# A change to a kernel

A Trainium2 kernel in raw Bass for eight cores. Each change is traced through the code before it is run; then its result is given, and at the end why.

## The inputs

The reference program's inputs, by name, type and shape, before any split over the cores:

~~~text
x: float32 [16, 128, 256]
ctx_512: float32 [16, 128, 64]
L0_xattn_Wc: float32 [256, 256]
L0_xattn_bc: float32 [256]
L0_ffn_gate_w: float32 [8, 256]
L0_ffn_w1: float32 [8, 256, 176]
L0_ffn_w3: float32 [8, 256, 176]
L0_ffn_w2: float32 [8, 176, 256]
L0_ffn_sw1: float32 [256, 352]
L0_ffn_sw3: float32 [256, 352]
L0_ffn_sw2: float32 [352, 256]
L1_ffn_router_w: float32 [256, 32]
L1_ffn_router_bias: float32 [32]
L1_ffn_w_gate: float32 [32, 256, 128]
L1_ffn_w_up: float32 [32, 256, 128]
L1_ffn_w_down: float32 [32, 128, 256]
L1_ffn_sw_gate: float32 [256, 256]
L1_ffn_sw_up: float32 [256, 256]
L1_ffn_sw_down: float32 [256, 256]
L2_xattn_Wq: float32 [256, 256]
L2_xattn_Wkv_expand: float32 [512, 64]
L2_xattn_Wout: float32 [256, 256]
L2_ffn_w_gate_up: float32 [2048, 256]
L2_ffn_w_proj: float32 [256, 1024]
L3_ffn_gate_w: float32 [8, 256]
L3_ffn_gate_bias: float32 [8]
L3_ffn_shared_gw: float32 [704, 256]
L3_ffn_shared_dw: float32 [256, 352]
L3_ffn_up_w: float32 [8, 352, 256]
L3_ffn_down_w: float32 [8, 256, 176]
~~~

## The kernel

This version passes the check below. Parts that the changes do not touch are left out, as marked.

~~~python
from collections import namedtuple
from contextlib import ExitStack
import numpy as np
import concourse.bass as bass
from concourse import mybir
from concourse.alu_op_type import AluOpType as ALU
F32 = mybir.dt.float32
F32R = mybir.dt.float32r
BF16 = mybir.dt.bfloat16
ACT = mybir.ActivationFunctionType
AX = mybir.AxisListType.X
CORES = 8
P = 128
NT = 2
T = NT * P
D = 256
KD = D // P
CD = 64
UNITS = 2 * NT
# ... lines 20 to 23 left out
ROUTED_SCALE = 2.5
BANK = 512
class Attention:
    def __init__(self, name, index, d, ng, own_kv, src, to_x, stats, keys, step):
        self.name, self.index, self.d, self.ng, self.slot = name, index, d, ng, P // ng
        self.own_kv = own_kv
        self.src, self.to_x = src, to_x
        self.stats = stats
        self.keys = keys
        self.rows = 3 * d
# ... lines 34 to 36 left out
        self.unit, self.step = UNITS * index, step
ATT = {
# ... lines 39 to 43 left out
def order(ng):
    res = [("T", 0, 0), ("K", 3, 0), ("F", 0, 0), ("F", 0, 1), ("T", 1, 0), ("K", 1, 0)]
# ... lines 46 to 60 left out
def with_others(stages, others, start, every=1):
    res = []
# ... lines 63 to 66 left out
def with_quant(stages, chunks, start):
# ... lines 68 to 70 left out
    at = [start + round(j * (len(stages) - 1 - start) / n) for j in range(n)]
    res = []
# ... lines 73 to 79 left out
N_GU = KD * 2 * 8 * P
# ... lines 81 to 92 left out
EI = 176
SHARED = 2 * EI
HIDDEN = SHARED + 8 * EI
NB8 = -(-HIDDEN // P)
HPAD = NB8 * P
NB32 = 34
NBQ = 8
W_UP, W_DOWN, W_C = KD * P, 2 * KD * P, 2 * KD * P + D
class Experts:
    def __init__(self, blocks, step, w, stats, route):
        self.n, self.step, self.w, self.stats, self.route = blocks, step, w, stats, route
F0 = Experts(NB8, 0, 0, 1, 0)
F1 = Experts(NB32, NB8, NB8, 3, 1)
F2 = Experts(NBQ, NB8 + NB32, None, 5, None)
F3 = Experts(NB8, NB8 + NB32 + NBQ, NB8 + NB32, 7, 2)
FFN = {"F0": F0, "F1": F1, "F2": F2, "F3": F3}
NW = 2 * NB8 + NB32
IDLE_START, IDLE_KEYS, IDLE_ATT = 9, 3, 18
IDLE_TURN = {"F0": 13, "F1": 6, "wq": 13, "F2": 13, "F3": 6}
# ... lines 112 to 118 stand in the diff
LW_C = sum(LIN_N[k] * LIN_K[k] for k in LIN_N)
TURNS = ["wc", "F0", "F1", "wq", "wout", "F2", "F3"]
TURN_LN = {"F0": 1, "F1": 3, "wq": 4, "F2": 5, "F3": 7}
PRODUCTS = ["wc", "F0", "F1", "wq", "wout", "F3"]
ROUTER = {"F0": "gate0", "F1": "router1", "F3": "gate3"}
FIRST_TILE_EARLY = ("F1", "F3")
KEYS1_AT = 3
KEYS2_AT = 4
KEYS2_UNITS = range(KEYS2_AT + 4, KEYS2_AT + 4 + 3 * UNITS, 3)
SEMAPHORES = (
# ... lines 129 to 138 stand in the diff
QUANT_AT = {F0: (range(KEYS1_AT, KEYS1_AT + 2 * TQ_F0, 2), 0),
            F1: (range(KEYS2_UNITS[-1] + 3, KEYS2_UNITS[-1] + 3 + 4 * TQ_F1, 4), TQ_F0 + TQ_A1)}
QUANT_STEPS = (("Qa", 0), ("Qg", 2), ("Qs", 2), ("Qw", 3), ("Qk", 3), ("Qd", 4), ("Qo", 5))
def ge(eng, semaphore, value):
    if value > 0:
        eng.wait_ge(semaphore, value)
def build(nc, x, ctx, lw, bias_c, bias_r, bias_g, wb, qw, out):
    stack = ExitStack()
    with stack:
        def sb(name, shape, dt=F32, where=stack):
            return where.enter_context(nc.sbuf_tensor(name, shape, dt))
        X = sb("X", [P, NT, D])
# ... lines 151 to 153 left out
        XT = sb("XT", [P, 2, KD, T], F32R)
# ... lines 155 to 158 left out
        IDENT = sb("IDENT", [P, P])
# ... lines 160 to 167 left out
        BG = sb("BG", [P, 8])
        ST6 = sb("ST6", [P, NT, 6])
        MV = sb("MV", [P, NT, 2])
        VE = sb("VE", [P, NT])
# ... lines 172 to 178 stand in the diff
        RI = sb("RI", [P, NT])
        RD = sb("RD", [P, 2, 16])
        ON = sb("ON", [P, 2, P])
        QX = sb("QX", [P, UNITS, BANK], F32R)
        KS1 = {"A1": sb("KS1_A1", [P, UNITS, 4 * P], F32R)}
        VU = {"A1": sb("VU_A1", [P, UNITS, 4, 36])}
        WQ = sb("WQ", [P, N_GU + NBQ * D], F32R)
# ... lines 186 to 190 left out
            KS1["A0"] = sb("KS1_A0", [P, UNITS, 2 * P], F32R, first_keys)
            VU["A0"] = sb("VU_A0", [P, UNITS, 2, 34], F32, first_keys)
        KS2 = sb("KS2", [P, UNITS, 4, 2, P], F32R)
        VU["A2"] = sb("VU_A2", [P, UNITS, 8, 34])
        with ExitStack() as att_stack:
            QXT1 = sb("QXT1", [P, 2, BANK], F32R, att_stack)
            QXT2 = sb("QXT2", [P, 2, BANK], F32R, att_stack)
# ... lines 198 to 212 stand in the diff
        def step_of(idx):
            return idx if idx < F3.w else idx + NBQ
        def turn_at(name):
            return NT * TURNS.index(name)
        def turn_bank(name, t):
            return B[(6 if name in FFN else 0) + t]
        def xn_at(name):
            return NT * list(TURN_LN).index(name)
        def mm_at(name):
            return sum(1 if p in FFN else NT for p in PRODUCTS[:PRODUCTS.index(name)])
# ... lines 223 to 229 stand in the diff
            return S.wlo, idx + 1 - sum(1 for i in LOW_BY_DVE if i < idx)
        def tokens(t):
            return bass.ts(t, P)
        def slots(view, a):
# ... lines 234 to 239 left out
        def quant_stages(f, i):
            if f not in QUANT_AT:
                return []
            steps, first = QUANT_AT[f]
# ... lines 244 to 248 left out
        def _(sp):
            sp.dma_start(X[:, 0], x[0]).then_inc(S.ld_x0, 16)
            sp.dma_start(CTX[:], ctx.rearrange("b p d -> p b d")).then_inc(S.ld_c, 16)
            sp.dma_start(X[:, 1], x[1]).then_inc(S.ld_x1, 16)
            def weights(idx):
                if idx >= RAW:
                    sp.wait_ge(*low_done(idx - RAW))
                sp.dma_start(WS[:, idx % RAW], wb[idx]).then_inc(WSEM[idx % RAW], 16)
            def quant_load(c):
                ge(sp, S.q_w, c - 1)
                sp.dma_start(QA[:, c % 2], qw[:, bass.ts(c, TQ_C)]).then_inc((S.ld_q0, S.ld_q1)[c % 2], 16)
            for idx in range(RAW):
                weights(idx)
            sp.dma_start(LWRAW[:], lw).then_inc(S.ld_lw, 16)
            for dst, src in ((BC, bias_c), (BR, bias_r), (BG, bias_g)):
                n = src.shape[0]
                sp.dma_start(dst[:], src.rearrange("(a n) -> a n", a=1).to_broadcast([P, n])).then_inc(S.ld_b, 16)
            for idx in range(RAW, NW):
                weights(idx)
                if idx == FIRST_SPLIT - 1:
                    sp.wait_ge(S.lwl, 1)
                    quant_load(0)
                    quant_load(1)
                for c in range(2, N_TQ):
# ... lines 273 to 277 left out
                    elif before < BEFORE_A2:
                        after = F1.w + QUANT_AT[F1][0][before - TQ_F0 - TQ_A1] + 3 + AHEAD + RAW
                    else:
                        after = F1.w + F1.n - 1 + AHEAD + RAW
# ... lines 282 to 288 stand in the diff
        @block.gpsimd
        def _(pool):
            made = [0]
            def const(ins):
                ins.then_inc(S.const, 1)
                made[0] += 1
                pool.wait_ge(S.const, made[0])
            def identity():
                const(nc.gpsimd.memset(IDENT[:], 0.0))
                nc.gpsimd.affine_select(out=IDENT[:], in_=IDENT[:], compare_op=ALU.not_equal, fill=1.0, base=0,
                                        pattern=[[-1, P]], channel_multiplier=1).then_inc(S.ident, 1)
                const(nc.gpsimd.memset(HALF[:], -0.5))
            def causal_masks():
                for n, (held, of_query, of_key) in enumerate(((KK, 1, -1), (AO, -1, 1))):
# ... lines 303 to 305 left out
                    nc.gpsimd.affine_select(out=view, in_=view, compare_op=ALU.is_ge, fill=NEG, base=0,
                                            pattern=[[0, 4], [of_key, P]], channel_multiplier=of_query).then_inc(S.mask, 1)
# ... lines 308 to 322 left out
            def own_values_zero():
                a = ATT["A2"]
                pool.wait_ge(S.o, UNITS)
# ... lines 326 to 331 left out
            def own_keys(n):
                a, b, u, k = ATT["A2"], n // 2, n % 2, n % 2
                src, dst = heads(KK[:, b, bass.ts(u, P)], a), slots(KU[:, k], a)
                if n == 0:
                    pool.wait_ge(S.kt, 2)
                    pool.wait_ge(S.kv_mm, NT)
                    nc.gpsimd.memset(KU[:].bitcast(F32), -1.0).then_inc(S.pad, 1)
                    pool.wait_ge(S.pad, 4)
                pool.wait_ge(S.kv_out, b + 1)
                ge(pool, S.ku_t, n - 1)
                nc.gpsimd.tensor_copy(dst[:, :, :, 0:a.d], src)
                nc.gpsimd.tensor_copy(dst[:, :, :, a.d:2 * a.d], src).then_inc(S.ku_hi, 1)
                pool.wait_ge(S.ku_hi, n + 1)
                nc.gpsimd.tensor_tensor(dst[:, :, :, 2 * a.d:3 * a.d], src, dst[:, :, :, 0:a.d].bitcast(F32),
                                        ALU.subtract).then_inc(S.ku, 1)
            def query_pads(a):
                ge(pool, S.rq, a.unit)
                for n in range(UNITS):
                    last = nc.gpsimd.memset(slots(QX[:, n], a)[:, :, :, a.rows:].bitcast(F32), 0.0)
                last.then_inc(S.qpad, 1)
            def split_low(idx):
# ... lines 353 to 362 stand in the diff
                    pool.wait_ge(S.q_k, c + 1)
                    pool.wait_ge(S.q_w, c + 1)
                    nc.gpsimd.tensor_tensor(QS[:, k], QK[:, k], QW[:, k], ALU.subtract).then_inc(S.q_d, 1)
                    pool.wait_ge(S.q_d, c + 1)
                    nc.gpsimd.tensor_tensor(QK[:, k], QW[:, k], QS[:, k], ALU.add).then_inc(S.q_r, 1)
            def group_ones():
                nc.gpsimd.memset(GROUP[:], 0.0).then_inc(S.group, 1)
                for g in range(P // TQ_G):
# ... lines 371 to 380 stand in the diff
                            own_keys(KEYS2_UNITS.index(i))
            identity()
            query_pads(ATT["A0"])
            zero_keys("A0")
# ... lines 385 to 391 left out
            nc.gpsimd.tensor_tensor(LW[:, 1], LWRAW[:], LW[:, 0].bitcast(F32), ALU.subtract).then_inc(S.lwl, 1)
            pool.wait_ge(S.ld_b, 3 * 16)
            pool.wait_ge(S.qh, UNITS)
            for t in range(NT):
                nc.gpsimd.tensor_tensor(X[:, t], X[:, t], BC[:], ALU.add).then_inc(S.wcb, 1)
# ... lines 397 to 409 stand in the diff
                quant(stage, c)
                if (stage, c) == ("O", 1):
                    root(3, 0)
            root(3, 1)
            experts(F1)
            query_pads(ATT["A2"])
            for t in range(NT):
                root(4, t)
            for stage, c, _ in ORDER["A2"]:
# ... lines 419 to 424 stand in the diff
            query_pads(ATT["A3"])
            for t in range(NT):
# ... lines 427 to 433 stand in the diff
            def split_high(idx):
                act.wait_ge(WSEM[idx % RAW], 16 * (idx // RAW + 1))
                if idx >= RING:
                    act.wait_ge(S.dn, step_of(idx - RING) + 1)
                nc.scalar.copy(WH[:, idx % RING], WS[:, idx % RAW]).then_inc(S.whi, 1)
# ... lines 439 to 447 left out
            def first_silu():
                act.wait_ge(S.ones, 1)
                nc.scalar.activation(ONE_SILU[:], ONES[:], ACT.Silu)
            def high(name):
                for t in range(NT):
                    act.wait_ge(S.ln_t, turn_at(name) + t + 1)
                    nc.scalar.copy(XT[:, 0, :, tokens(t)], turn_bank(name, t)[:, 0:D].rearrange("p (c q) -> p c q", c=KD)).then_inc(S.ln_hi, 1)
            def query_high(a, xbase, n):
                b, u = n // 2, n % 2
                if n == 0:
                    act.wait_ge(S.qpad, a.index + 1)
# ... lines 459 to 461 left out
                else:
                    act.wait_ge(S.ln_out, out_at("wq") + b + 1)
                    src = AO[:, b, bass.ts(u, P)]
                nc.scalar.copy(slots(QX[:, n], a)[:, :, :, 2 * a.d:3 * a.d], heads(src, a)).then_inc(S.qhi, 1)
# ... lines 466 to 479 left out
            def attention(a, xbase=None):
# ... lines 481 to 483 left out
                for stage, n, s in ORDER[a.name]:
# ... lines 485 to 512 left out
                    if stage == "M":
                        act.wait_ge(S.mask, 2)
                        nc.scalar.copy((MQ, MK)[n][:], (KK, AO)[n][:].rearrange("p t d -> p (t d)")).then_inc(S.mask, 1)
            def exponentials(f):
                if f is F0:
                    act.wait_ge(S.re, 1)
                    nc.scalar.activation(R8[1][:], R8[0][:], ACT.Exp).then_inc(S.ep, 1)
                else:
                    act.wait_ge(S.ln_out, out_at("F1" if f is F1 else "F3") + 1)
                    n = 32 if f is F1 else 8
                    nc.scalar.activation((RT if f is F1 else R8)[0][:], LG[:, :, 0:n], ACT.Exp).then_inc(S.ep, 1)
            def own_keys(at):
                if at == 0:
                    act.wait_ge(S.kv_t, 1)
                    nc.scalar.copy(XTC[:, 0], B[6][0:CD, 0:T]).then_inc(S.kv_hi, 1)
                if at == 3:
                    a = ATT["A2"]
                    act.wait_ge(S.vu, 3)
                    for t in range(NT):
                        act.wait_ge(S.kv_mm, t + 1)
                        of_v = B[6 + t][:, D:].rearrange("p (u g j d) -> p u g j d", u=2, g=a.ng, j=4)
                        for u in range(2):
                            for g in range(a.ng):
                                c = g * (a.d + 1)
                                nc.scalar.copy(VU["A2"][:, 2 * t + u, 4 * g:4 * g + 4, c:c + a.d], of_v[:, u, g])
                        nc.scalar.copy(KK[:, t], B[6 + t][:, 0:D]).then_inc(S.kv_out, 1)
                if at + KEYS2_AT - 4 in KEYS2_UNITS:
                    n = KEYS2_UNITS.index(at + KEYS2_AT - 4)
                    act.wait_ge(S.ku_t, n + 1)
                    act.wait_ge(S.pad, 3)
                    a = ATT["A2"]
                    for g in range(a.ng):
                        row = slice(g * a.slot, (g + 1) * a.slot)
                        last = nc.scalar.copy(KS2[row, n, :, g], B[6 + n % 2][row].rearrange("p (j k) -> p j k", j=4))
                    last.then_inc(S.k2own, 1)
            def experts(f):
                def silu(i):
                    n = f.step + i
                    act.wait_ge(S.gate, n + 1)
                    ge(act, S.mul, n - 2)
# ... lines 553 to 573 stand in the diff
                    for stage, c in quant_stages(f, i):
# ... lines 575 to 582 stand in the diff
            high("wc")
# ... lines 584 to 594 stand in the diff
            high("F2")
            experts(F2)
            attention(ATT["A3"], 2 * UNITS)
            high("F3")
# ... lines 599 to 601 left out
        def _(dve):
            linked = [0]
            def link(ins):
                ins.then_inc(S.chain, 1)
                linked[0] += 1
                dve.wait_ge(S.chain, linked[0])
            def stats(k, t):
                n = NT * k + t
                nc.vector.bn_stats(ST6[:, t], X[:, t]).then_inc(S.bn, 1)
                dve.wait_ge(S.bn, n + 1)
                nc.vector.bn_aggr(MV[:, t], ST6[:, t]).then_inc(S.ag, 1)
                dve.wait_ge(S.ag, n + 1)
                nc.vector.tensor_scalar(VE[:, t:t + 1], MV[:, t, 1:2], LN_EPS, None, ALU.add).then_inc(S.ve, 1)
            def normalise(k, t, cols, signal):
                dve.wait_ge(S.rs, NT * k + t + 1)
                nc.vector.tensor_scalar(XN[:, t, cols], X[:, t, cols], MV[:, t, 0:1], RS[:, t:t + 1],
                                        ALU.subtract, ALU.mult).then_inc(signal, 1)
            def keys(name):
# ... lines 620 to 627 left out
                nc.vector.tensor_tensor(kx[:, :, 2 * a.d:3 * a.d], of_ctx, kx[:, :, 0:a.d].bitcast(F32),
                                        ALU.subtract).then_inc(S.kx, 1)
            def turn(name):
# ... lines 631 to 633 left out
                for t in range(NT):
# ... lines 635 to 637 left out
                    hi = XT[:, 0, :, tokens(t)]
                    nc.vector.tensor_tensor(XT[:, 1, :, tokens(t)], turn_bank(name, t)[:, 0:D].rearrange("p (c q) -> p c q", c=KD),
                                            hi.bitcast(F32), ALU.subtract).then_inc(S.ln_lo, 1)
            def product(name, stats_of=None):
                for t in range(NT):
                    dve.wait_ge(S.ln_mm, mm_at(name) + t + 1)
                    got = B[2 + t][:, 0:D]
# ... lines 645 to 652 left out
            def logits(f):
# ... lines 654 to 657 left out
                got = B[5][:, 0:NT * n].rearrange("p (t n) -> p t n", t=NT)
                nc.vector.tensor_scalar(LG[:, :, 0:n], got, 1.0 if f is F0 else -1.0, None, ALU.mult).then_inc(S.ln_out, 1)
                if f is F0:
                    dve.wait_ge(S.ln_out, out_at(name) + 1)
# ... lines 662 to 680 left out
            def route_of_8(f, part):
                r0, r1, r5 = R8[0][:], R8[1][:], R8[5][:]
                soft = f is F0
                if part == 0:
                    logits(f)
                    if soft:
                        of_all = LG[:, :, 0:8]
                        link(nc.vector.tensor_reduce(R1[:], of_all, AX, ALU.max))
                        nc.vector.tensor_tensor(r0, of_all, R1[:].unsqueeze(2).to_broadcast([P, NT, 8]),
                                                ALU.subtract).then_inc(S.re, 1)
                if part == 1:
                    dve.wait_ge(S.ep, f.route + 1)
                    if soft:
                        total = share(r1, 8)
                        link(nc.vector.tensor_tensor(r0, r1, total, ALU.mult))
                    else:
                        inverse_of_one_more(r0)
                        link(nc.vector.tensor_tensor(r1, r0, BG[:].unsqueeze(1).to_broadcast([P, NT, 8]), ALU.add))
                    largest(r0 if soft else r1, 2)
                if part == 2:
# ... lines 701 to 718 stand in the diff
                four = biased.rearrange("p t (g i) -> p t g i", i=4)
                if part == 0:
                    logits(f)
                if part == 1:
                    dve.wait_ge(S.ep, f.route + 1)
# ... lines 724 to 742 left out
                    link(nc.vector.tensor_scalar(masked, masked, 0.0, None, ALU.add))
                    largest(masked, 8)
                    mark(masked, biased, masked)
                if part == 5:
# ... lines 747 to 753 stand in the diff
                if a.src == "x":
                    normalise(a.stats, b, cols, S.axn)
                    src = heads(XN[:, b, cols], a)
                    nc.vector.tensor_scalar(qx[:, :, :, 0:a.d], heads(X[:, b, cols], a), MV[:, b, 0:1], RS[:, b:b + 1],
                                            ALU.subtract, ALU.mult).then_inc(S.qh, 1)
                else:
                    src = heads(AO[:, b, cols], a)
                    dve.wait_ge(S.ln_out, out_at("wq") + b + 1)
                    nc.vector.tensor_copy(qx[:, :, :, 0:a.d], src).then_inc(S.qh, 1)
                dve.wait_ge(S.qh, a.unit + n + 1)
                nc.vector.tensor_tensor(qx[:, :, :, a.d:2 * a.d], src, qx[:, :, :, 0:a.d].bitcast(F32),
                                        ALU.subtract).then_inc(S.qlo, 1)
            def quant(stage, c, bank):
                k = c % 2
                if stage == "Qs":
                    dve.wait_ge(S.q_sum, c + 1)
                    ge(dve, S.q_r, c - 1)
                    nc.vector.tensor_scalar(QS[:, k], bank[:], 1.0 / TQ_G, 1e-8, ALU.mult, ALU.max).then_inc(S.q_s, 1)
                if stage == "Qk":
# ... lines 773 to 778 left out
                    nc.vector.tensor_tensor(QK[:, k], QK[:, k], QG[:, k], ALU.mult).then_inc(S.q_k, 1)
                if stage == "Qd":
                    dve.wait_ge(S.q_k, c + 1)
                    dve.wait_ge(S.q_w, c + 1)
                    nc.vector.tensor_tensor(QS[:, k], QK[:, k], QW[:, k], ALU.subtract).then_inc(S.q_d, 1)
                    dve.wait_ge(S.q_d, c + 1)
                    nc.vector.tensor_tensor(QK[:, k], QW[:, k], QS[:, k], ALU.add).then_inc(S.q_r, 1)
            def attention(a, to_stats=None):
                dve.wait_ge(S.qpad, a.index + 1)
# ... lines 788 to 790 left out
                for stage, n, s in ORDER[a.name]:
# ... lines 792 to 801 left out
                    if stage == "O":
                        b, cols = n // 2, bass.ts(n % 2, P)
                        if a.to_x and n == 2:
                            dve.wait_ge(S.qhi, a.unit + 2)
# ... lines 806 to 808 left out
                        got = bank[:, 0:4 * a.m].rearrange("p (j g c) -> p j g c", j=4, g=a.ng)
                        rd = RD[:, n % 2, 0:4 * a.ng].rearrange("p (j g) -> p j g", j=4)
                        nc.vector.reciprocal(rd, got[:, :, :, a.d]).then_inc(S.rd, 1)
                        dve.wait_ge(S.rd, u0 + 1)
                        dst = ON[:, n % 2] if a.to_x else AO[:, b, cols]
                        done = nc.vector.tensor_tensor(heads(dst, a), got[:, :, :, 0:a.d],
                                                       rd.unsqueeze(3).to_broadcast([P, 4, a.ng, a.d]), ALU.mult)
                        if a.to_x:
                            done.then_inc(S.on, 1)
                            dve.wait_ge(S.on, on + n + 1)
                            done = nc.vector.tensor_tensor(X[:, b, cols], X[:, b, cols], ON[:, n % 2], ALU.add)
                        done.then_inc(S.o, 1)
# ... lines 821 to 825 left out
                    if stage == "W":
                        dve.wait_ge(S.whi, n + 1)
                        nc.vector.tensor_tensor(WL[:, n % RING], WS[:, n % RAW], WH[:, n % RING].bitcast(F32),
                                                ALU.subtract).then_inc(S.wlo_dve, 1)
            def own_keys():
# ... lines 831 to 898 stand in the diff
                    for t in range(NT):
# ... lines 900 to 912 stand in the diff
                        stats(to_stats, t)
            nc.vector.memset(XT[:, 0].bitcast(F32), 1.0)
            nc.vector.memset(ONES[:], 1.0).then_inc(S.ones, 1)
            for t in range(NT):
# ... lines 917 to 933 left out
            turn("F2")
            experts(F2, 6)
            attention(ATT["A3"], 7)
            turn("F3")
# ... lines 938 to 947 stand in the diff
            def keys(name, bank):
                j = key_index(name)
                pe.wait_ge(S.kx, j + 1)
                for n in range(UNITS):
                    last = nc.tensor.transpose(bank[:, tokens(n)], KX[:, tokens(n)].bitcast(F32), IDENT[:])
                last.then_inc(S.kt, 1)
            def turn(name):
                for t in range(NT):
# ... lines 956 to 960 left out
                    else:
                        a = ATT["A0" if name == "wc" else "A2"]
                        pe.wait_ge(S.o, a.unit + 2 * t + 2)
# ... lines 964 to 969 left out
            def router(name):
                n, at = LIN_N[ROUTER[name]], LIN_AT[ROUTER[name]]
                for t in range(NT):
                    res = B[5][:, bass.ts(t, n)]
                    for part in range(2):
                        pe.wait_ge((S.ln_hi, S.ln_lo)[part], turn_at(name) + t + 1)
# ... lines 976 to 982 left out
            def product(name):
                pe.wait_ge(S.lwl, 1)
                n = LIN_N[name]
                for t in range(NT):
                    pe.wait_ge(S.ln_lo, turn_at(name) + t + 1)
                    res = B[2 + t][:, 0:n]
# ... lines 989 to 997 left out
            def attention(a):
                def turned(stage, n):
# ... lines 1000 to 1044 left out
                for stage, n, s in ORDER[a.name]:
# ... lines 1046 to 1065 left out
                    elif stage == "O":
                        bank = turned("O", n)
                        pe.wait_ge(S.ot, a.unit + n + 1)
# ... lines 1069 to 1071 left out
            def own_keys(at):
                if at == 0:
                    for t in range(NT):
                        last = nc.tensor.transpose(B[6][0:CD, tokens(t)], CTX[:, t], IDENT[:])
                    last.then_inc(S.kv_t, 1)
                if at == 2:
                    pe.wait_ge(S.kv_lo, 1)
                    w = bass.ds(LIN_AT["wkv"], LIN_N["wkv"])
                    for t in range(NT):
                        three(B[6 + t][:], XTC[:, 0, tokens(t)], XTC[:, 1, tokens(t)], LW[0:CD, 0, w],
                              LW[0:CD, 1, w]).then_inc(S.kv_mm, 1)
                if at + KEYS2_AT - 3 in KEYS2_UNITS:
                    n = KEYS2_UNITS.index(at + KEYS2_AT - 3)
                    pe.wait_ge(S.ku, n + 1)
                    pe.wait_ge(S.kv_out, NT)
                    ge(pe, S.k2own, n - 1)
                    for j in range(4):
                        last = nc.tensor.transpose(B[6 + n % 2][:, tokens(j)], KU[:, n % 2, tokens(j)].bitcast(F32), IDENT[:])
                    last.then_inc(S.ku_t, 1)
            def experts(name):
                f = FFN[name]
                def gate_up(i):
                    n = f.step + i
                    if f is F2:
                        pe.wait_ge(S.q_out, N_TQ)
                    else:
                        pe.wait_ge(*low_done(f.w + i))
                        k = (f.w + i) % RING
                    ge(pe, S.mul, n - 1)
                    if i == 0 and f is not F2:
                        router(name)
                    for bank, side, signal in ((B[n % 2], 0, S.gate), (B[2 + n % 2], 1, S.gu)):
                        for part in range(2):
                            if i == 0 and side == 0:
                                pe.wait_ge((S.ln_hi, S.ln_lo)[part], turn_at(name) + NT)
                            for c in range(KD):
                                x, first, final = XT[:, part, c], part == 0 and c == 0, part == 1 and c == KD - 1
                                if f is F2:
                                    w = WQ[:, bass.ts((2 * c + side) * NBQ + i, P)]
                                    last = nc.tensor.matmul(bank[:, 0:T], w, x, start=first, stop=final)
                                    continue
                                at = bass.ds(side * W_UP + c * P, P)
                                last = nc.tensor.matmul(bank[:, 0:T], WH[:, k, at], x, start=first, stop=final)
# ... lines 1115 to 1133 stand in the diff
                            res, w = B[6 + t][:, 0:D], WQ[:, bass.ds(N_GU + i * D, D)]
                            nc.tensor.matmul(res, hi, w, start=i == 0, stop=False)
                            last = nc.tensor.matmul(res, lo, w, start=False, stop=i == f.n - 1)
# ... lines 1137 to 1146 stand in the diff
                    for t in range(NT):
                        last = nc.tensor.matmul(B[4 + t][:, 0:2], SQ[:, i % 2, tokens(t)], ONES[:], start=i == 0, stop=i == f.n - 1)
                    last.then_inc(S.ss, 1)
# ... lines 1150 to 1163 stand in the diff
                        if stage == "Qs":
                            if f is F0:
                                pe.wait_ge(S.k2, 2)
                            else:
                                pe.wait_ge(S.k2own, UNITS)
# ... lines 1169 to 1172 left out
            pe.wait_ge(S.ones, 1)
# ... lines 1174 to 1201 left out
def _blocks(gate, up, down):
    n = -(-gate.shape[1] // P)
    res = np.zeros((n, P, W_C), np.float32)
# ... lines 1205 to 1208 left out
    for at, w in ((0, gate), (W_UP, up)):
# ... lines 1210 to 1215 left out
def layout(i):
# ... lines 1217 to 1227 left out
    w0 = _blocks(cat([i["L0_ffn_sw1"], _wide(i["L0_ffn_w1"])], 1), cat([i["L0_ffn_sw3"], _wide(i["L0_ffn_w3"])], 1),
                 cat([i["L0_ffn_sw2"], i["L0_ffn_w2"].reshape(-1, D)]))
    w1 = _blocks(cat([i["L1_ffn_sw_gate"], _wide(i["L1_ffn_w_gate"])], 1), cat([i["L1_ffn_sw_up"], _wide(i["L1_ffn_w_up"])], 1),
                 cat([i["L1_ffn_sw_down"], i["L1_ffn_w_down"].reshape(-1, D)]))
    e3, s3 = i["L3_ffn_up_w"].transpose(0, 2, 1), i["L3_ffn_shared_gw"].T
    w3 = _blocks(cat([s3[:, SHARED:], _wide(e3[:, :, 0:EI])], 1), cat([s3[:, 0:SHARED], _wide(e3[:, :, EI:])], 1),
# ... lines 1234 to 1250 left out
~~~

## The check

Each version is built for the chip and then run in the instruction-level simulator with its race detector on. The run must end, and the outputs must be finite and agree with the reference within bounds. A version can fail by a data race, a semaphore race, a deadlock, NaN or inf, wrong values, a read of memory that it has not written, or a refusal by the build. The simulator fills memory that was never written with NaN and refuses most reads of bytes that still belong to an earlier tile.

## Change 1, to the kernel above

~~~diff
--- before.py
+++ after.py
@@ -112,7 +112,10 @@
 RAW, RING = 4, 8
 LAG = 3
 AHEAD = RING - LAG - 1
+HALF_E = 32
+TURN_AT = 3
 FIRST_SPLIT = 6
+EARLY = 4
 LIN_N = {"gate0": 8, "wc": 256, "router1": 32, "wq": 256, "wkv": 512, "wout": 256, "gate3": 8}
 LIN_K = {k: 1 if k == "wkv" else KD for k in LIN_N}
 LIN_AT = {k: sum(LIN_N[j] * LIN_K[j] for j in list(LIN_N)[:i]) for i, k in enumerate(LIN_N)}
@@ -129,10 +132,10 @@
     "ld_x0 ld_x1 ld_c ld_b ld_lw st_out0 st_out1 const ident mask pad lwh lwl chain "
     "bn ag ve rs ep "
     "ln_xn ln_t ln_hi ln_lo ln_mm ln_out wcb "
-    "re wgt wgx wgx_shared "
+    "re wgt wts wtt wtk sel sw "
     "kx kt k2 vu kv_t kv_hi kv_lo kv_mm kv_out ku_hi ku ku_t k2own "
     "axn qh qhi qlo tq q1 f mx rq q2 st ex pv ot tb rd on o qpad "
-    "w0 w1 w2 w3 whi wlo wlo_dve gate gu sil mul av wb ah al dn y ones sq ss ms rms acc "
+    "w0 w1 w2 w3 whi wlo wlo_dve gate gu sil mul wb ah al dn ones sq ss ms rms acc "
     "ld_q0 ld_q1 group q_w q_g q_a q_sum q_s q_k q_d q_r q_out"
 ).split()
 Semaphores = namedtuple("Semaphores", SEMAPHORES)
@@ -172,7 +175,10 @@
         RS = sb("RS", [P, NT])
         HALF = sb("HALF", [P, NT])
         LG = sb("LG", [P, NT, 32])
-        WGT = sb("WGT", [P, NT, 32])
+        WTS = sb("WTS", [P, NT, 2 * HALF_E], F32R)
+        WT = sb("WT", [2 * HALF_E, T], F32R)
+        SEL8 = sb("SEL8", [2 * HALF_E, HPAD], F32R)
+        SEL32 = sb("SEL32", [2 * HALF_E, HALF_E], F32R)
         RT = [sb(f"RT{i}", [P, NT, 32]) for i in range(3)]
         R8 = [sb(f"R8_{i}", [P, NT, 8]) for i in range(6)]
         R1 = sb("R1", [P, NT])
@@ -198,15 +204,14 @@
             EX = sb("EX", [P, 4, BANK], F32, att_stack)
             OT = sb("OT", [P, 2, BANK], F32, att_stack)
         SIL = sb("SIL", [P, 3, T])
-        AV = sb("AV", [P, 3, T])
         AH = sb("AH", [P, 3, T], F32R)
         AL = sb("AL", [P, 3, T], F32R)
-        WGX = sb("WGX", [P, NT, HPAD])
+        SQ = sb("SQ", [P, 2, T])
+        sb("UNUSED", [P, 10 * BANK - 11 * T])
         with ExitStack() as lw_stack:
             LWRAW = sb("LWRAW", [P, LW_C], F32, lw_stack)
         QA = sb("QA", [P, 2, TQ_C])
         QW, QG, QU, QS, QK = (sb(f"Q{n}", [P, 2, TQ_C], BF16) for n in "WGUSK")
-        SQ = sb("SQ", [P, 2, T])
         B = [stack.enter_context(nc.psum_tensor(f"B{i}", [P, BANK], F32)) for i in range(8)]
         S = Semaphores(*(stack.enter_context(nc.semaphore(n)) for n in SEMAPHORES))
         WSEM = (S.w0, S.w1, S.w2, S.w3)
@@ -223,7 +228,13 @@
         def out_at(name):
             return mm_at(name)
         def routed_at(f, i):
-            return max(0, i - 2) + (NB8 - 2 if f is F3 else 0)
+            return max(0, i - 2) + {F0: 0, F1: NB8 - 2, F2: 0, F3: NB8 + NB32 - 4}[f]
+        def routed(f):
+            return f in (F0, F1, F3)
+        def down_bank(f, t):
+            return B[5][:, bass.ts(t, D)] if f is F1 else B[6 + t][:, 0:D]
+        def hidden(n):
+            return B[2 + n % 2][:, T:2 * T]
         def low_done(idx):
             if idx in LOW_BY_DVE:
                 return S.wlo_dve, LOW_BY_DVE.index(idx) + 1
@@ -282,7 +293,7 @@
                     if idx == after:
                         quant_load(c)
             for t in range(NT):
-                sp.wait_ge(S.acc, 2 * NT + t + 1)
+                sp.wait_ge(S.acc, 3 * NT + t + 1)
                 sp.dma_start(out[t], X[:, t]).then_inc((S.st_out0, S.st_out1)[t], 16)
             sp.wait_ge(S.st_out0, 16)
             sp.wait_ge(S.st_out1, 16)
@@ -353,10 +364,22 @@
                 pool.wait_ge(S.whi, idx + 1)
                 nc.gpsimd.tensor_tensor(WL[:, idx % RING], WS[:, idx % RAW], WH[:, idx % RING].bitcast(F32),
                                         ALU.subtract).then_inc(S.wlo, 1)
-            def weight_columns_shared(attention):
-                pool.wait_ge(S.o, attention.unit + UNITS)
-                nc.gpsimd.memset(WGX[:, :, 2 * P:SHARED], 1.0)
-                nc.gpsimd.memset(WGX[:, :, HIDDEN:], 1.0).then_inc(S.wgx_shared, 1)
+            def whose_hidden():
+                for half in range(2):
+                    rows = slice(half * HALF_E, (half + 1) * HALF_E)
+                    const(nc.gpsimd.memset(SEL8[rows].bitcast(F32), 1.0))
+                    const(nc.gpsimd.affine_select(out=SEL8[rows], in_=SEL8[rows].bitcast(F32), compare_op=ALU.is_ge, fill=0.0, base=0,
+                                                  pattern=[[1, HPAD]], channel_multiplier=-EI))
+                    nc.gpsimd.affine_select(out=SEL8[rows], in_=SEL8[rows].bitcast(F32), compare_op=ALU.is_ge, fill=0.0, base=EI - 1,
+                                            pattern=[[-1, HPAD]], channel_multiplier=EI).then_inc(S.sel, 1)
+                    const(nc.gpsimd.memset(SEL32[rows].bitcast(F32), 0.0))
+                    nc.gpsimd.affine_select(out=SEL32[rows], in_=SEL32[rows].bitcast(F32), compare_op=ALU.not_equal, fill=1.0, base=0,
+                                            pattern=[[-1, HALF_E]], channel_multiplier=1).then_inc(S.sel, 1)
+                    pool.wait_ge(S.sel, 2 * half + 2)
+            def shared_weights(turned):
+                ge(pool, S.wtt, turned)
+                const(nc.gpsimd.memset(WTS[:].bitcast(F32), 0.0))
+                nc.gpsimd.memset(WTS[:, :, 0:2].bitcast(F32), 1.0).then_inc(S.wts, 1)
             def quant(stage, c):
                 if stage == "Qk":
                     k = c % 2
@@ -371,10 +394,13 @@
                     pool.wait_ge(S.group, g + 1)
                     nc.gpsimd.memset(GROUP[bass.ts(g, TQ_G), bass.ts(g, TQ_G)], 1.0).then_inc(S.group, 1)
                 pool.wait_ge(S.group, 1 + P // TQ_G)
+            def early(f):
+                for i in range(EARLY):
+                    split_low(f.w + AHEAD + i)
             def experts(f):
                 for i in range(f.n):
                     ahead = f.w + i + AHEAD
-                    if FIRST_SPLIT <= ahead < NW:
+                    if FIRST_SPLIT <= ahead < NW and not (f is not F0 and i < EARLY):
                         split_low(ahead)
                     if f is F1:
                         if i in KEYS2_UNITS:
@@ -397,13 +423,15 @@
             zero_keys("A1")
             values("A1")
             group_ones()
-            weight_columns_shared(ATT["A0"])
+            shared_weights(0)
+            whose_hidden()
             for t in range(NT):
                 root(1, t)
             experts(F0)
             query_pads(ATT["A1"])
             for t in range(NT):
                 root(2, t)
+            early(F1)
             causal_masks()
             own_values_zero()
             for stage, c, _ in ORDER["A1"]:
@@ -419,6 +447,8 @@
                 quant(stage, c)
             for t in range(NT):
                 root(5, t)
+            early(F3)
+            shared_weights(2)
             for t in range(NT):
                 pool.wait_ge(S.ms, t + 1)
                 nc.gpsimd.tensor_tensor(RI[:, t:t + 1], R1[:, t:t + 1], HALF[:, t:t + 1], ALU.pow).then_inc(S.rms, 1)
@@ -427,7 +457,6 @@
                 root(6, t)
             for t in range(NT):
                 root(7, t)
-            weight_columns_shared(ATT["A3"])
             experts(F3)
         @block.scalar
         def _(act):
@@ -553,21 +582,22 @@
                     nc.scalar.activation(SIL[:, n % 3], B[n % 2][:, 0:T], ACT.Silu).then_inc(S.sil, 1)
                 def hidden_high(i):
                     n = f.step + i
-                    if f in (F0, F3) and i >= 2:
-                        act.wait_ge(S.av, routed_at(f, i) + 1)
-                    else:
-                        act.wait_ge(S.mul, n + 1)
+                    act.wait_ge(S.mul, n + 1)
                     if f is F2:
                         ge(act, S.ss, i - 1)
-                        nc.scalar.activation(SQ[:, i % 2], AV[:, n % 3], ACT.Square).then_inc(S.sq, 1)
+                        nc.scalar.activation(SQ[:, i % 2], hidden(n), ACT.Square).then_inc(S.sq, 1)
                     ge(act, S.dn, n - 2)
-                    nc.scalar.copy(AH[:, n % 3], AV[:, n % 3]).then_inc(S.ah, 1)
-                parted = 2 if f in (F0, F3) else 1
+                    nc.scalar.copy(AH[:, n % 3], hidden(n)).then_inc(S.ah, 1)
+                def token_weights():
+                    act.wait_ge(S.wtt, f.route + 1)
+                    nc.scalar.copy(WT[:], B[4][0:2 * HALF_E, 0:T]).then_inc(S.wtk, 1)
                 for i in range(f.n):
                     silu(i)
-                    if i >= parted:
-                        hidden_high(i - parted)
-                    if f is not F2 and FIRST_SPLIT <= f.w + i + AHEAD < NW:
+                    if routed(f) and i == TURN_AT:
+                        token_weights()
+                    if i >= 1:
+                        hidden_high(i - 1)
+                    if routed(f) and FIRST_SPLIT <= f.w + i + AHEAD < NW and not (f is not F0 and i < EARLY):
                         split_high(f.w + i + AHEAD)
                     if f is F0 and i == KEYS1_AT:
                         keys("A1", B[5])
@@ -575,8 +605,10 @@
                         quant(stage, c)
                     if f is F1:
                         own_keys(i - KEYS2_AT)
-                for i in range(f.n - parted, f.n):
-                    hidden_high(i)
+                hidden_high(f.n - 1)
+            def early(f):
+                for i in range(EARLY):
+                    split_high(f.w + AHEAD + i)
             act.wait_ge(S.ident, 1)
             nc.scalar.copy(IDENTR[:], IDENT[:]).then_inc(S.ident, 1)
             attention(ATT["A0"], 0)
@@ -584,11 +616,13 @@
             high("F0")
             exponentials(F0)
             experts(F0)
+            early(F1)
             attention(ATT["A1"], UNITS)
             high("F1")
             exponentials(F1)
             experts(F1)
             high("wq")
+            early(F3)
             attention(ATT["A2"])
             first_silu()
             high("wout")
@@ -701,18 +735,13 @@
                     mark(r5, r5, r0 if soft else r1)
                     link(nc.vector.tensor_tensor(r1, r1 if soft else r0, r5, ALU.mult))
                     total = share(r1, 8)
-                    nc.vector.tensor_tensor(WGT[:, :, 0:8], r1, total, ALU.mult).then_inc(S.wgt, 1)
-                if 2 <= part < 6:
-                    weight_columns(f, part - 2)
-            def weight_columns(f, pair):
-                if pair == 0:
-                    dve.wait_ge(S.wgt, f.route + 1)
-                    dve.wait_ge(S.wgx_shared, 1 if f is F0 else 2)
-                cols = bass.ds(SHARED + 2 * pair * EI, 2 * EI)
-                for t in range(NT):
-                    last = nc.vector.tensor_copy(WGX[:, t, cols].rearrange("p (e i) -> p e i", i=EI),
-                                                 WGT[:, t, 2 * pair:2 * pair + 2].unsqueeze(2).to_broadcast([P, 2, EI]))
-                last.then_inc(S.wgx, 1)
+                    link(nc.vector.tensor_tensor(r1, r1, total, ALU.mult))
+                    dve.wait_ge(S.wts, 1 if soft else 2)
+                    weights_in_two(r1, 2, 8)
+            def weights_in_two(v, at, n):
+                high, low = WTS[:, :, at:at + n], WTS[:, :, HALF_E + at:HALF_E + at + n]
+                link(nc.vector.tensor_copy(high, v))
+                nc.vector.tensor_tensor(low, v, high.bitcast(F32), ALU.subtract).then_inc(S.wgt, 1)
             def route_of_32(f, part):
                 r0, r1, r2, r3, r4, r5 = (r[:] for r in R8)
                 chances, biased, masked = (r[:] for r in RT)
@@ -747,7 +776,9 @@
                     link(nc.vector.tensor_tensor(chances, chances, masked, ALU.mult))
                     total = share(chances, 32)
                     link(nc.vector.tensor_tensor(chances, chances, total, ALU.mult))
-                    nc.vector.tensor_scalar(WGT[:], chances, ROUTED_SCALE, None, ALU.mult).then_inc(S.wgt, 1)
+                    link(nc.vector.tensor_scalar(chances, chances, ROUTED_SCALE, None, ALU.mult))
+                    dve.wait_ge(S.wtt, 1)
+                    weights_in_two(chances, 0, 32)
             def queries(a, n):
                 b, cols = n // 2, bass.ts(n % 2, P)
                 qx = slots(QX[:, n], a)
@@ -831,68 +862,54 @@
                 dve.wait_ge(S.kv_hi, 1)
                 nc.vector.tensor_tensor(XTC[:, 1], B[6][0:CD, 0:T], XTC[:, 0].bitcast(F32), ALU.subtract).then_inc(S.kv_lo, 1)
             def experts(f, to_stats=None):
+                def weigh(i):
+                    n = f.step + i
+                    dve.wait_ge(S.sil, n + 1)
+                    dve.wait_ge(S.wb, routed_at(f, i) + 1)
+                    nc.vector.tensor_tensor(SIL[:, n % 3], B[4][:, bass.ts(i % 2, T)], SIL[:, n % 3], ALU.mult).then_inc(S.sw, 1)
                 def mul(i):
                     n = f.step + i
+                    if routed(f) and i >= 2:
+                        weigh(i)
+                        dve.wait_ge(S.sw, routed_at(f, i) + 1)
+                    else:
+                        dve.wait_ge(S.sil, n + 1)
                     dve.wait_ge(S.gu, n + 1)
-                    dve.wait_ge(S.sil, n + 1)
-                    ge(dve, S.al, n - 2)
-                    nc.vector.tensor_tensor(AV[:, n % 3], B[2 + n % 2][:, 0:T], SIL[:, n % 3], ALU.mult).then_inc(S.mul, 1)
-                def weigh(i):
-                    n = f.step + i
-                    dve.wait_ge(S.mul, n + 1)
-                    dve.wait_ge(S.wb, routed_at(f, i) + 1)
-                    nc.vector.tensor_tensor(AV[:, n % 3], B[4][:, 0:T], AV[:, n % 3], ALU.mult).then_inc(S.av, 1)
+                    ge(dve, S.al, n - 1)
+                    nc.vector.tensor_tensor(hidden(n), B[2 + n % 2][:, 0:T], SIL[:, n % 3], ALU.mult).then_inc(S.mul, 1)
                 def low(i):
                     n = f.step + i
                     dve.wait_ge(S.ah, n + 1)
                     ge(dve, S.dn, n - 2)
-                    nc.vector.tensor_tensor(AL[:, n % 3], AV[:, n % 3], AH[:, n % 3].bitcast(F32), ALU.subtract).then_inc(S.al, 1)
-                def add(i):
-                    n = f.step + i
-                    dve.wait_ge(S.dn, n + 1)
-                    ge(dve, S.y, i)
-                    for t in range(NT):
-                        got = B[4 + n % 2][:, bass.ts(t, D)]
-                        if i < 2:
-                            last = nc.vector.tensor_tensor(X[:, t], got, X[:, t], ALU.add)
-                        else:
-                            last = nc.vector.scalar_tensor_tensor(out=X[:, t], in0=got, scalar=WGT[:, t, i - 2:i - 1],
-                                                                  in1=X[:, t], op0=ALU.mult, op1=ALU.add)
-                    last.then_inc(S.y, 1)
+                    nc.vector.tensor_tensor(AL[:, n % 3], hidden(n), AH[:, n % 3].bitcast(F32), ALU.subtract).then_inc(S.al, 1)
                 def route(part):
                     if f is F1:
                         route_of_32(f, part)
                     elif f is not F2:
                         route_of_8(f, part)
-                parted = 2 if f in (F0, F3) else 1
                 route(0)
                 for i in range(f.n):
                     mul(i)
-                    if i >= parted:
-                        low(i - parted)
-                    route(i + 1)
-                    if f in (F0, F3) and i >= 3:
-                        weigh(i - 1)
-                    if f is F1:
-                        if i >= LAG:
-                            add(i - LAG)
-                        if i == KEYS2_AT:
-                            own_keys()
+                    if i == 0:
+                        route(1)
+                        if f is F1:
+                            route(2)
+                    else:
+                        low(i - 1)
+                    if i == 1:
+                        if f is F1:
+                            route(3)
+                            route(4)
+                            route(5)
+                        else:
+                            route(2)
+                    if f is F1 and i == KEYS2_AT:
+                        own_keys()
                     if f is F0 and i == KEYS1_AT - 1:
                         keys("A1")
                     for stage, c in quant_stages(f, i):
                         quant(stage, c, B[5 if f is F0 else 6])
-                if f in (F0, F3):
-                    weigh(f.n - 1)
-                for i in range(f.n - parted, f.n):
-                    low(i)
-                if f is F1:
-                    for i in range(f.n - LAG, f.n):
-                        add(i)
-                    dve.wait_ge(S.y, f.n)
-                    for t in range(NT):
-                        stats(to_stats, t)
-                    return
+                low(f.n - 1)
                 dve.wait_ge(S.dn, f.step + f.n)
                 if f is F2:
                     dve.wait_ge(S.ss, f.n)
@@ -900,13 +917,13 @@
                         nc.vector.tensor_scalar(R1[:, t:t + 1], B[4 + t][:, 0:1], 1.0 / (f.n * P), RMS_EPS,
                                                 ALU.mult, ALU.add).then_inc(S.ms, 1)
                 for t in range(NT):
-                    at = NT * (F0, F2, F3).index(f) + t
+                    at = NT * (F0, F1, F2, F3).index(f) + t
                     if f is F2:
                         dve.wait_ge(S.rms, t + 1)
                         done = nc.vector.scalar_tensor_tensor(out=X[:, t], in0=B[6 + t][:, 0:D], scalar=RI[:, t:t + 1],
                                                               in1=X[:, t], op0=ALU.mult, op1=ALU.add)
                     else:
-                        done = nc.vector.tensor_tensor(X[:, t], B[6 + t][:, 0:D], X[:, t], ALU.add)
+                        done = nc.vector.tensor_tensor(X[:, t], down_bank(f, t), X[:, t], ALU.add)
                     done.then_inc(S.acc, 1)
                     if to_stats:
                         dve.wait_ge(S.acc, at + 1)
@@ -938,10 +955,10 @@
             experts(F3)
         @block.tensor
         def _(pe):
-            def three(res, l_hi, l_lo, r_hi, r_lo, first=True, last=True):
-                nc.tensor.matmul(res, l_hi, r_hi, start=first, stop=False)
-                nc.tensor.matmul(res, l_hi, r_lo, start=False, stop=False)
-                return nc.tensor.matmul(res, l_lo, r_hi, start=False, stop=last)
+            def three(res, l_hi, l_lo, r_hi, r_lo, first=True, last=True, halves=False):
+                nc.tensor.matmul(res, l_hi, r_hi, start=first, stop=False, skip_group_check=halves)
+                nc.tensor.matmul(res, l_hi, r_lo, start=False, stop=False, skip_group_check=halves)
+                return nc.tensor.matmul(res, l_lo, r_hi, start=False, stop=last, skip_group_check=halves)
             def keep_clock(n, bank, by, of):
                 for _ in range(n):
                     nc.tensor.matmul(bank[:, 0:of.shape[1]], by, of, start=True, stop=True)
@@ -1115,19 +1132,25 @@
                                 if part == 0:
                                     nc.tensor.matmul(bank[:, 0:T], WL[:, k, at], x, start=False, stop=False)
                         last.then_inc(signal, 1)
+                def weights_turned():
+                    pe.wait_ge(S.wgt, f.route + 1)
+                    for t in range(NT):
+                        last = nc.tensor.transpose(B[4][0:2 * HALF_E, tokens(t)], WTS[:, t].bitcast(F32), IDENT[:])
+                    last.then_inc(S.wtt, 1)
                 def weights_to_hidden(i):
-                    n = f.step + i
-                    pairs = min(4, -(-((i + 1) * P - SHARED) // (2 * EI)))
-                    pe.wait_ge(S.wgx, (0 if f is F0 else 4) + pairs)
-                    ge(pe, S.av, routed_at(f, i))
-                    for t in range(NT):
-                        last = nc.tensor.transpose(B[4][:, tokens(t)], WGX[:, t, bass.ts(i, P)], IDENT[:])
-                    last.then_inc(S.wb, 1)
+                    if i == 2:
+                        pe.wait_ge(S.wtk, f.route + 1)
+                        pe.wait_ge(S.sel, 4)
+                    if i >= 4:
+                        pe.wait_ge(S.sw, routed_at(f, i) - 1)
+                    whose = SEL32[:, i - 2:i - 1].to_broadcast([2 * HALF_E, P]) if f is F1 else SEL8[:, bass.ts(i, P)]
+                    nc.tensor.matmul(B[4][:, bass.ts(i % 2, T)], whose, WT[:], start=True, stop=True,
+                                     skip_group_check=True).then_inc(S.wb, 1)
                 def down(i):
                     n = f.step + i
                     pe.wait_ge(S.al, n + 1)
-                    if f is F1:
-                        ge(pe, S.y, i - 1)
+                    if f is F1 and i == 0:
+                        pe.wait_ge(S.ln_out, out_at("F1") + 1)
                     for t in range(NT):
                         hi, lo = AH[:, n % 3, tokens(t)], AL[:, n % 3, tokens(t)]
                         if f is F2:
@@ -1137,10 +1160,7 @@
                             continue
                         k = (f.w + i) % RING
                         w_hi, w_lo = WH[:, k, W_DOWN:], WL[:, k, W_DOWN:]
-                        if f is F1:
-                            last = three(B[4 + n % 2][:, bass.ts(t, D)], hi, lo, w_hi, w_lo)
-                        else:
-                            last = three(B[6 + t][:, 0:D], hi, lo, w_hi, w_lo, i == 0, i == f.n - 1)
+                        last = three(down_bank(f, t), hi, lo, w_hi, w_lo, i == 0 and (f is not F1 or t == 0), i == f.n - 1, f is F1)
                     last.then_inc(S.dn, 1)
                 def squares(i):
                     pe.wait_ge(S.sq, i + 1)
@@ -1150,14 +1170,19 @@
                 if f is F2:
                     keep_clock(2, B[1], IDENTR[:], KS1["A1"][:, 0])
                 for i in range(f.n + LAG):
+                    if routed(f) and TURN_AT < i < f.n:
+                        weights_to_hidden(i)
                     if i < f.n:
                         gate_up(i)
-                    if f in (F0, F3) and 2 <= i - 1 < f.n:
-                        weights_to_hidden(i - 1)
-                    if i >= LAG:
-                        if f is F2:
-                            squares(i - LAG)
+                    if f is F2 and i >= LAG:
+                        squares(i - LAG)
+                    if i >= LAG and not (routed(f) and i == TURN_AT + 1):
                         down(i - LAG)
+                    if routed(f) and i == TURN_AT:
+                        down(i + 1 - LAG)
+                        weights_turned()
+                        weights_to_hidden(2)
+                        weights_to_hidden(3)
                     if f is F0 and i == KEYS1_AT:
                         keys("A1", B[5])
                     for stage, c in quant_stages(f, i):
~~~

### Trace

**Step 1. The diff, hunk by hunk.**
- Constants: `HALF_E = 32`, `TURN_AT = 3`, `EARLY = 4`.
- Semaphores: `wgx`, `wgx_shared`, `av`, `y` go; `wts wtt wtk sel sw` come.
- SBUF: `WGT` gives way to `WTS`, `WT`, `SEL8`, `SEL32`. `AV` and `WGX` go, `SQ` moves, `UNUSED` pads.
- Helpers: `routed_at` recounted; `routed`, `down_bank` (F1 in `B[5]` halves), `hidden(n)` in `B[2 + n % 2][:, T:2 * T]`.
- SP: the output waits on `acc` of `3 * NT + t + 1`.
- Pool: `whose_hidden`, `shared_weights`, `early`; splits of i < 4 are skipped for F1 and F3.
- ACT: hidden read from PSUM, `token_weights` copies `B[4]` to `WT`, `early`.
- DVE: weights go to `WTS`; `weigh` scales `SIL` before `mul`; `add` is removed.
- PE: `weights_turned`, `weights_to_hidden` by matmul into `B[4]` halves, F1 accumulates in `B[5]`, the loop is reordered.

**Step 2. Space and overlay.** The attention buffers take QXT1 1024 + QXT2 1024 + EX 2048 + OT 1024 = 5120 words. The new set is SIL, AH, AL (9T) and SQ (2T), 2816 words, plus `10 * BANK - 11 * T` = 2304, which is 5120. `LWRAW` therefore begins past the attention buffers as the early load needs. The new base tensors take 512 + 1024 + 7168 + 128 = 8832 bytes. Between 6144 and 8192 bytes leave the tail and 256 leave with `WGT`. The total cannot be formed from the printed lines.

**Step 3. Selectors and weights.** HPAD is 14 * 128 = 1792. Row p of `SEL8` is 1 for 176p <= h <= 176p + 175, in both halves. `WTS[:, :, 0:2]` is 1 for the two shared rows, and experts sit at 2 to 9. Columns 1760 to 1791 meet row 10, whose weight is 0. `SEL32` column i - 2 runs over 0 to 31 for i = 2 to 33. The bytes of `WTS` are written by `shared_weights` before `wts`, which `route_of_8` waits on; PE waits on `sel` of 4. Each is written before it is read.

**Step 4. Operands.** `weigh` takes `B[4]` and `SIL`; `mul` takes `B[2 + n % 2]` and `SIL`; `low` takes `hidden(n)` and `AH`. Each has one PSUM input, the limit the Trainium skill's PSUM page gives for VectorE, and the PSUM write of `mul` is fp32. Legal.

**Step 5. F1's two sums in `B[5]`.** Does `start` for one half destroy the other? It is true only at i == 0 and t == 0. That clears the bits of the whole bank, so t = 1 first overwrites and later adds. The wait on `ln_out` keeps `down(0)` behind the read of the logits. Closed by `i == 0 and (f is not F1 or t == 0)`.

**Step 6. Early splits.** `early(F1)` splits 14 + 4 + 0..3 = 18 to 21, and ACT waits for `dn` up to 14, all of F0. `early(F3)` splits 52 to 55, with `dn` up to 48, the last of F1. The loops resume at 22 and 56. SP loads of 18 to 21 wait for low parts 14 to 17, split within F0. The counts agree.

**Step 7. First trips of F0 on DVE.** The order follows from `mul(i)`, then `route` or `low(i - 1)`.
- i = 0: `mul(0)` gives mul = 1; `route(1)`.
- i = 1: `mul(1)` gives mul = 2; `low(0)` gives al = 1; `route(2)` ends in `weights_in_two`, wgt = 1.
- i = 2: `mul(2)` enters `if routed(f) and i >= 2:` and calls `weigh(2)`. That waits on sil >= 3 and on `S.wb, routed_at(f, i) + 1`, which is max(0, 0) + 0 + 1 = 1. Only after `mul(2)` comes `low(1)`, which would give al = 2.

**Step 8. First trips of F0 on PE.**
- i = 0, 1, 2: `gate_up(0)`, `gate_up(1)`, `gate_up(2)`; the last waits on mul >= 1. No `down`, since `i >= LAG` is false, and no `weights_to_hidden`, since `TURN_AT < i` is false.
- i = 3: `gate_up(3)` waits on mul >= 2, which is met. `i >= LAG` and i is not 4, so `down(0)` waits on al >= 1, also met.
- Still i = 3: `if routed(f) and i == TURN_AT:` runs `down(i + 1 - LAG)`, which is `down(1)`. It begins `pe.wait_ge(S.al, n + 1)` with n = 1, so al >= 2.
- Only behind that stand `weights_turned()`, `weights_to_hidden(2)` (wb = 1) and `weights_to_hidden(3)`.

**Step 9. Can wb reach 1 or al reach 2 by another path?** The printed increments of `wb` are all in `weights_to_hidden`. For F0 its first call stands behind `down(1)`, because the call at the loop's head needs i >= 4. The increments of `al` are one per `low`, and `low(1)` stands behind `mul(2)`. F0 is the first `experts` phase, so no earlier count helps. ACT does not break it: at i = 2 it does `silu(2)` and `hidden_high(1)`, so `ah` reaches 2, yet `low(1)` is not issued while the DVE queue stands at its wait on `wb`. At i = 3 ACT's `token_weights` waits on `wtt`, which also lies behind `down(1)`.

The cycle is: DVE `weigh(2)` waits for wb = 1; PE gives it after `down(1)`; `down(1)` waits for al = 2; DVE gives that after `weigh(2)`. Each wait is issued by its queue in program order, so no timing escapes it.

**Step 10. Remaining places.** `hidden(n - 2)` shares its bank with the up output of `gate_up(n)`. The latter waits only for mul >= n - 1, so ACT's copy or DVE's `low` of n - 2 can meet the PE write in one bank at disjoint columns. The Trainium skill's PSUM page counts that as a collision. `B[4]` halves have the same shape: `weights_to_hidden(i)` can write while `weigh(i - 1)` reads. In F0, `gate_up(2)` against `hidden_high(0)` could meet before the stall, but only on some schedules, and no printed line shows whether the detector counts disjoint columns of one bank.

**Step 11. Weighing.** The certain fault is the cycle of Steps 7 to 9, met at the third hidden block of F0 on every schedule. The bank sharing is possible but depends on timing and on the detector. The forecast is that the run does not end: PE stays at `down(1)` on `S.al` while DVE stays in `weigh(2)` on `S.wb`.

Verdict before the run: it deadlocks (chance of passing: 3 in 100).

### Result

The version failed with a data race.

~~~text
PsumBankConflict: PSUM bank conflict (core 0): Activation READ(B2) and the earlier PE WRITE(B2) both use PSUM bank 2, partitions 0-31, and nothing orders them: the earlier instruction is PE instruction #184 and engine Activation is only synchronized with PE instructions through #166.
Prior Instruction I-3277 :  PE Matmult out=[dt.float32@B2_set:[[512, 128], [1, 256]]] in=[dt.float32r@XT_set+768:[[1024, 128], [1, 256]], dt.float32r@WH_set+1920:[[6144, 128], [1, 128]]] start_tensor_calc=False stop_tensor_calc=True tile_size=(128, 128) tile_position=(0, 0)  update:S[gu]++1
Current Instruction I-636 : ACT TensorCopy wait:S[mul]>=1 out=[dt.float32r@AH_set:[[768, 128], [1, 256]]] in=[dt.float32@B2_set+256:[[512, 128], [1, 256]]]  update:S[ah]++1
~~~

## Trying a fix

Step 10 found it: Activation's `hidden_high(0)`, held only by `mul>=1`, reads B2 while PE #184, `gate_up(2)`, writes it. `gate_up` must wait for `al`. The `B[4]` halves (Step 10) need `weigh(i - 1)` first; Steps 7-9's cycle needs the turn one trip earlier.

~~~diff
--- before.py
+++ after.py
@@ -114,5 +114,5 @@
 AHEAD = RING - LAG - 1
 HALF_E = 32
-TURN_AT = 3
+TURN_AT = 2
 FIRST_SPLIT = 6
 EARLY = 4
@@ -1115,5 +1115,5 @@
                         pe.wait_ge(*low_done(f.w + i))
                         k = (f.w + i) % RING
-                    ge(pe, S.mul, n - 1)
+                    ge(pe, S.al, n - 1)
                     if i == 0 and f is not F2:
                         router(name)
@@ -1142,6 +1142,6 @@
                         pe.wait_ge(S.wtk, f.route + 1)
                         pe.wait_ge(S.sel, 4)
-                    if i >= 4:
-                        pe.wait_ge(S.sw, routed_at(f, i) - 1)
+                    if i >= 3:
+                        pe.wait_ge(S.sw, routed_at(f, i))
                     whose = SEL32[:, i - 2:i - 1].to_broadcast([2 * HALF_E, P]) if f is F1 else SEL8[:, bass.ts(i, P)]
                     nc.tensor.matmul(B[4][:, bass.ts(i % 2, T)], whose, WT[:], start=True, stop=True,
@@ -1183,5 +1183,4 @@
                         weights_turned()
                         weights_to_hidden(2)
-                        weights_to_hidden(3)
                     if f is F0 and i == KEYS1_AT:
                         keys("A1", B[5])
~~~

`al` of n - 1 follows `mul`, ACT's copy and `low` of block n - 2, so both banks are free. At trip 2 PE runs `down(0)`, which needs only `low(0)`, then the turn and `weights_to_hidden(2)`, releasing `weigh(2)`. `weights_to_hidden(3)` comes at the next trip after `weigh(2)`. Tighter waits could close a cycle through the left-out quantisation or key lines, or expose a hidden value fault; the printed order shows none. Chance of passing: 82 in 100.

The patched version passed the check.

The run confirms the four edits together, in the check and not on a chip; none was tested alone. The patch cures the bank fault but orders more than needed: `ge(pe, S.al, n - 1)` also holds the gate side, whose bank needs only `silu(n - 2)`. The wait that keeps `weights_to_hidden(i)` behind `weigh(i - 1)` is not excess, since both halves of `B[4]` lie in one bank. That `down(0)` "needs only `low(0)`" is false in F1, where it also waits on `S.ln_out`.

## Why change 1 failed

The rule, from the message, is that two engines using one PSUM bank in the same quadrant of 32 partitions need an order between them. In the passing kernel PE's wait on `mul` was enough: ACT read `AV` in SBUF, and only DVE's `mul` read the up bank. The PSUM page measured a TensorE write against a ScalarE read in one bank and quadrant, disjoint columns included, as a collision with wrong data, so a chip can read wrong data when the two overlap in time.

The trace in hindsight. Step 11 went wrong, resting on Step 10's "only on some schedules". Step 10 had the pair but assumed that overlap in time was needed. The check looks for a missing order, and by the printed lines one count of `mul` released both sides, so the pair is unordered on every schedule. Step 8 already places `gate_up(2)` before `down(1)`, so the conflict is met before PE could stall. The message settles the doubt about disjoint columns: the detector still reports the bank.

The cycle of Steps 7 to 9 holds on recount but was not run, since the check stopped earlier. The patched version lacks it: `low(1)` still follows `mul(2)`, but with `TURN_AT = 2` the turn and `weights_to_hidden(2)` stand behind `down(0)`, and `down(1)` comes at i == 4. Step 10's `B[4]` conflict was also real by the code (not run): from i == 4 on the wait on `S.sw` gave `routed_at(f, i) - 1`, covering only `weigh(i - 2)`, and `weights_to_hidden(3)` had no wait on `S.sw`. The patched version waits for `routed_at(f, i)`, which covers `weigh(i - 1)`.

To carry over. When an intermediate moves from SBUF into the unused half of a PSUM bank, check that the next access to that bank by another engine, in the same quadrant, is ordered after the last access to either half, and rank a missing order in the race-detected run by where its instructions issue, not by how likely they overlap.
